# A change to a kernel

A Trainium2 kernel in raw Bass. Each change is traced through the code before it is run; then its result is given, and at the end why.

## The inputs

From the reference program:

~~~python
kernel_name = 'mk_seq_preln_d1_jaxref_r8_e30e4d'
~~~

The reference program's inputs, by name, type and shape:

~~~text
L0_attn_resid_stream: float32 [4, 1024, 128]
L0_attn_attn_mask: int32 [2, 256]
L0_attn_W_q: float32 [16, 128, 64]
L0_attn_W_k: float32 [16, 128, 64]
L0_attn_W_v: float32 [16, 128, 64]
L0_attn_W_o: float32 [16, 64, 128]
L0_attn_b_q: float32 [16, 64]
L0_attn_b_k: float32 [16, 64]
L0_attn_b_v: float32 [16, 64]
L0_attn_b_o: float32 [128]
L0_attn_ln_w: float32 [128]
L0_attn_ln_b: float32 [128]
L0_ffn_enc_W: float32 [128, 256]
L0_ffn_enc_b: float32 [256]
L0_ffn_s2c_W: float32 [256, 64]
L0_ffn_s2c_b: float32 [64]
L0_ffn_rW1: float32 [64, 64]
L0_ffn_rb1: float32 [64]
L0_ffn_rW2: float32 [64, 8]
L0_ffn_rb2: float32 [8]
L0_ffn_We1: float32 [8, 64, 128]
L0_ffn_be1: float32 [8, 128]
L0_ffn_We2: float32 [8, 128, 64]
L0_ffn_be2: float32 [8, 64]
L0_ffn_c2s_W: float32 [64, 256]
L0_ffn_c2s_b: float32 [256]
L0_ffn_dec_W: float32 [256, 128]
L0_ffn_dec_b: float32 [128]
L0_ffn_ln_g: float32 [128]
L0_ffn_ln_b: float32 [128]
~~~

## The kernel

This version passes the check below. Parts that the changes do not touch are left out, as marked.

~~~python
from contextlib import ExitStack
import numpy as np
import concourse.bass as bass
from concourse import mybir
F32 = mybir.dt.float32
F32R = mybir.dt.float32r
ACT = mybir.ActivationFunctionType
ALU = mybir.AluOpType
AXIS_X = mybir.AxisListType.X
P = 128
B, S, D = 4, 1024, 128
NH, DH = 16, 64
HP = NH // 2
STEPS = B * HP
QT = S // P
UNITS = 2 * QT
NT = B * S // P
CH = 512
NC = B * S // CH
TC = CH // P
HID, M, E = 256, 64, 8
HB = HID // P
LOW = 32
TR = 32
EPS = 1e-5
GSTEPS = 15
DMA = 16
SPREADS = 2
BIG = 3.0e38
RING = 4
def build_program(nc, a, out):
    with ExitStack() as ctx:
        def sb(name, shape, dt=F32):
            return ctx.enter_context(nc.sbuf_tensor(name, shape, dt))
        def sem(name):
            return ctx.enter_context(nc.semaphore(name))
        X = sb("X", [P, NT, D])
        xt_dram = nc.dram_tensor("xt_scratch", (P, B * S), F32, kind="Internal").ap()
        v_dram = nc.dram_tensor("v_scratch", (2, P, S), F32, kind="Internal").ap()
        gate_dram = nc.dram_tensor("gate_scratch", (2, E, CH), F32, kind="Internal").ap()
        rcp_dram = nc.dram_tensor("rcp_scratch", (2, 2, P // TR * TC, TR), F32, kind="Internal").ap()
        IDENT = sb("IDENT", [P, P])
        MASK = sb("MASK", [P, S])
        WO = sb("WO", [P, HP, D])
        WV = sb("WV", [P, NH, DH])
        BV = sb("BV", [P, NH * DH])
        BVT = sb("BVT", [P, HP])
        BO = sb("BO", [P, D])
        BQK = sb("BQK", [P, NH])
        BQKS = sb("BQKS", [P, 2])
        QKSCALE = sb("QKSCALE", [P, 1])
        LNW = sb("LNW", [P, 1])
        LNB = sb("LNB", [P, 1])
        EPST = sb("EPST", [P, 1])
        EPS4 = sb("EPS4", [P, 1])
        WQK, XTB = sb("WQK", [P, 2, P]), sb("XTB", [P, S])
        XW = sb("XW", [P, S])
        WF = sb("WF", [P, S + 2 * P], F32R)
        RAW = sb("RAW", [P, 4, CH])
        QS = sb("QS", [P, 2, S], F32R)
        KHP, KLP = (sb(name, [P, 2, 2, S], F32R) for name in ("KHP", "KLP"))
        KH, KL = ([x[:, i] for i in range(2)] for x in (KHP, KLP))
        V = sb("V", [P, QT, P])
        VR = sb("VR", [P, P // TR, QT, P])
        SSB = [sb(f"SSB{i}", [P, S]) for i in range(2)]
        PRS = sb("PRS", [P, 2 * (1 + 2 + 3 + 4) * P])
        PRL = [sb(f"PRL{i}", [P, S]) for i in range(RING)]
        NM = sb("NM", [P, 2 * UNITS])
        L = sb("L", [P, 2 * UNITS])
        RCP = sb("RCP", [P, 2, TR])
        RT = sb("RT", [P, 2, TR])
        RSB = sb("RSB", [P, 2, CH])
        OT = sb("OT", [P, CH])
        PTZ = sb("PTZ", [P, QT * 9 * P + 2 * CH + P])
        ZN = [PTZ[:, QT * 9 * P + i * CH:QT * 9 * P + (i + 1) * CH] for i in range(2)]
        def exps_of(n):
            w = (n // 2 + 1) * P
            if n >= UNITS // 2:
                return PRL[n % RING][:, 0:w]
            t = n // 2
            c0 = t * (t + 1) * P + n % 2 * w
            return PRS[:, c0:c0 + w]
        def turned_of(n):
            t, h = n // 2, n % 2
            w = (t + 1) * P
            r = t if h == 0 else QT - 1 - t
            c0 = r * 9 * P + h * (r + 1) * P
            return PTZ[:, c0:c0 + w]
        def turned_block(h, kt, j, rows):
            key = slice(kt * P + j * TR, kt * P + (j + 1) * TR)
            step = (9 + h) * P
            tiles = PTZ[rows, h * P:h * P + QT * step].rearrange("p (r c) -> p r c", c=step)
            if h == 0:
                return tiles[:, kt:QT, key]
            return tiles[:, 0:QT - kt, key][:, ::-1, :]
        NST = BV[:, 0:6 * NT].rearrange("p (t c) -> p t c", c=6)
        NMV = BV[:, 6 * NT:8 * NT].rearrange("p (t c) -> p t c", c=2)
        NSD, NRS, NVAR, NSD2, NRS2, NSCALE = (BV[:, (8 + i) * NT:(9 + i) * NT] for i in range(6))
        NY = [t.rearrange("p (t d) -> p t d", d=D) for t in (SSB[0][:, :], XW[:, :], PRL[3][:, :], RSB[:, :, :].rearrange("p g c -> p (g c)"))]
        XST = [XTB[:, :], PTZ[:, QT * 9 * P:QT * 9 * P + 2 * CH], XW[:, :], BV[:, :]]
        LOWER = sb("LOWER", [P, E, E])
        WE1_RAW = XTB[:, :].rearrange("p (e h) -> p e h", e=E)
        W2 = XW[:, 0:E * M].rearrange("p (e m) -> p e m", e=E)
        DECW = XW[:, 512:768].rearrange("p (m d) -> p m d", m=HB)
        C2SW = XW[:, 768:1024]
        wv = WV[:, :, :].rearrange("p h e -> p (h e)")
        ENCW = wv[:, 0:256]
        S2CW = wv[:, 256:512].rearrange("p (m c) -> p m c", m=HB)
        DECB = wv[:, 512:640]
        LNG = wv[:, 640:768]
        LNBB = wv[:, 768:896]
# ... lines 112 to 117 left out
        HIGH = KL[0][:, 0, :]
        HIGH1 = KL[0][:, 1, 0:P]
        ONES = BV[:, 128:256]
        FST = BV[:, 256:256 + 6 * NT].rearrange("p (t c) -> p t c", c=6)
        FMV = BV[:, 448:448 + 2 * NT].rearrange("p (t c) -> p t c", c=2)
        FSD, FRS = BV[:, 512:512 + NT], BV[:, 544:544 + NT]
        CH_ = [KH[0][:, i, 0:CH] for i in range(2)]
        CL_ = [KH[0][:, i, CH:S] for i in range(2)]
        tiled = lambda f: f.rearrange("p (t d) -> p t d", d=P)
        YF, YT = tiled(RAW[:, 0, :]), RAW[:, 1, :]
        ET = [RAW[:, 2 + i, :] for i in range(2)]
        C32, T1 = (V[:, i * TC:(i + 1) * TC, :].rearrange("p t d -> p (t d)") for i in range(2))
        O = PRS[:, 0:CH]
        small = lambda i, n=TC * E: PRS[:, CH + i:CH + i + n]
        per = lambda x: x.rearrange("p (t e) -> p t e", e=E)
        LG, LM, EX, PB, RK, G1 = (per(small(32 * i)) for i in range(6))
        MX, SUM, RSUM, GS, RG = (small(192 + 4 * i, TC) for i in range(5))
        GR, EQ = (PRS[:, 2 * CH + 256 * i:2 * CH + 256 * i + TC * E * E].rearrange("p (t e f) -> p t e f", e=E, f=E) for i in range(2))
        F = [PTZ[:, i * CH:(i + 1) * CH] for i in range(12)]
        H, OG, SMT = F[0:4], F[4:8], F[8:10]
        GE, GT = (PRS[:, 2 * CH + 512 + i * TC * E:2 * CH + 512 + (i + 1) * TC * E] for i in range(2))
        GATES = [VR[:, i * 2:i * 2 + 2, :, :].rearrange("p a t c -> p (a t c)").rearrange("p (e n) -> p e n", n=CH) for i in range(2)]
        DT, DD = tiled(F[10]), tiled(F[11])
        NRM, PRO, OUT = tiled(SSB[0][:, 0:CH]), tiled(SSB[0][:, CH:S]), tiled(SSB[1][:, 0:CH])
        ST2, MV2, SD2, RS2 = (sb("ST2", [P, TC, 6]), sb("MV2", [P, TC, 2]), sb("SD2", [P, TC]), sb("RS2", [P, TC]))
        SP_ = [ctx.enter_context(nc.psum_tensor(f"SPS{i}", [P, S], F32)) for i in range(2)]
        ZB = ctx.enter_context(nc.psum_tensor("ZB", [P, P // TR, CH], F32))
        TB, Z, MB = [ZB[:, 0, :], ZB[:, 1, :]], ZB[:, 2, :], ZB[:, 3, :]
        NB = [(SP_[0][:, 0:CH], SP_[0][:, CH:S]), (SP_[1][:, 0:CH], SP_[1][:, CH:S])]
        NB = [NB[0], (TB[0], TB[1]), (Z, MB), (TB[0], TB[1])]
        QKB = [MB, Z, SP_[1][:, 0:CH], SP_[1][:, CH:S]]
        GB = [SP_[0][:, 0:CH], SP_[0][:, CH:S]]
        WB = [Z, GB[0], GB[1], Z]
        A0, A1 = SP_[1][:, 0:CH], SP_[1][:, CH:S]
        wv_loaded = sem("wv_loaded"); wo_loaded = sem("wo_loaded"); bqk_loaded = sem("bqk_loaded")
        x_loaded = [sem(f"x_loaded{b}") for b in range(B)]
# ... lines 154 to 170 left out
        v_stored = [sem(f"v_stored{i}") for i in range(2)]
        v_early = sem("v_early"); v_late = sem("v_late")
        pv_done = sem("pv_done"); z_copied = sem("z_copied"); zn_done = sem("zn_done")
# ... lines 174 to 178 left out
        f_loaded = sem("f_loaded"); f_late = sem("f_late"); f_high = sem("f_high"); f_weights = sem("f_weights"); zeroed = sem("zeroed")
        f_sums = sem("f_sums"); f_biases = sem("f_biases")
        f_stats = sem("f_stats"); f_aggr = sem("f_aggr"); f_sd = sem("f_sd"); f_rs = sem("f_rs")
        f_centred = sem("f_centred"); f_y = sem("f_y")
        f_turned = sem("f_turned"); f_yt = sem("f_yt"); f_enc = sem("f_enc"); f_et = sem("f_et")
        f_s2c = sem("f_s2c"); f_c32 = sem("f_c32"); f_cl = sem("f_cl")
        f_r1 = sem("f_r1"); f_t1 = sem("f_t1"); f_lg = sem("f_lg"); gate_step = sem("gate_step"); f_ex = sem("f_ex")
        f_gates = sem("f_gates"); f_gt = sem("f_gt"); f_written = sem("f_written"); f_spread = sem("f_spread")
        f_h = sem("f_h"); f_relu = sem("f_relu"); f_w2 = sem("f_w2"); f_og = sem("f_og"); f_pairs = sem("f_pairs"); f_o = sem("f_o")
        f_c2s = sem("f_c2s"); f_smt = sem("f_smt"); f_dec = sem("f_dec")
        f_d = sem("f_d"); f_dt = sem("f_dt")
        g_stats = sem("g_stats"); g_aggr = sem("g_aggr"); g_sd = sem("g_sd"); g_rs = sem("g_rs"); g_y = sem("g_y")
        nrm_free = sem("nrm_free"); f_shifted = sem("f_shifted"); f_out = sem("f_out"); stored = sem("stored")
        lower_set = sem("lower_set")
        def wait(eng, s, value):
            if not isinstance(value, int) or value > 0:
                eng.wait_ge(s, value)
        block = ctx.enter_context(nc.Block())
        def each_step(eng, body):
            body(0, 0, 0, True, False)
            with eng.Fori(0, STEPS // 2 - 1) as j:
                body(j * 2 + 1, j, 1, False, False)
                body(j * 2 + 2, j + 1, 0, False, False)
            body(STEPS - 1, STEPS // 2 - 1, 1, False, True)
        FNORM = (slice(0, QT), slice(QT, NT - QT), slice(NT - QT, NT))
        NORM_TILES = (slice(0, QT), slice(QT, NT))
        def each_chunk(eng, body):
            body(0, 0, True, False)
            with eng.Fori(0, NC // 2 - 1) as j:
                body(j * 2 + 1, 1, False, False)
                body(j * 2 + 2, 0, False, False)
            body(NC - 1, 1, False, True)
        def spread_count(it):
            return (it + 1) * (SPREADS * DMA)
        def staged_count(it):
            return it * (3 * DMA) + 2 * DMA
        FFN_LOADS, FFN_LATE = 15, 12
        def stage_x(sp, it, c):
            part = bass.ds(((it // HP) % B) * S + c * CH, CH)
            if isinstance(it, int) and it == 2:
                sp.wait_ge(v_filled, 3 + c)
            else:
                sp.wait_ge(qk_filled, it * 4)
                sp.nop(nofuse=True)
            sp.dma_start(XTB[:, c * CH:(c + 1) * CH], xt_dram[:, part]).then_inc(x_staged[c], DMA)
        def stage_xv(sp, it):
            sp.wait_ge(v_filled, it * 2)
            sp.nop(nofuse=True)
            sp.dma_start(XW[:, :], xt_dram[:, bass.ds(((it // HP) % B) * S, S)]).then_inc(xv_staged, DMA)
        def stage(sp, it):
            pair = it % HP
            if not (isinstance(it, int) and it == 0):
                sp.wait_ge(qk_evac, it * 4)
                sp.nop(nofuse=True)
            sp.dma_start(WQK[:, :, 0:DH], a["W_q"][bass.ds(pair * 2, 2), :, :].rearrange("h d e -> d h e")).then_inc(staged, DMA)
            sp.dma_start(WQK[:, :, DH:P], a["W_k"][bass.ds(pair * 2, 2), :, :].rearrange("h d e -> d h e")).then_inc(staged, DMA)
            if not (isinstance(it, int) and it == 0):
                sp.dma_start(BQKS[:, :], BQK[:, bass.ds(pair * 2, 2)]).then_inc(staged, DMA)
        def spread(sp, it, par, c):
            part = slice(c * CH, (c + 1) * CH)
            sp.wait_ge(k_split, it * 4 + 2 * c + 2)
            for x in (KH[par], KL[par]):
                sp.dma_start(x[0:DH, :, part].bitcast(F32), x[DH:P, :, part].bitcast(F32)).then_inc(keys_spread[c], DMA)
        def store_v(sp, it, par):
            sp.wait_ge(v_evac, it * 2 + 2)
            sp.dma_start(v_dram[par], V[:, :, :].rearrange("p t c -> p (t c)")).then_inc(v_stored[par], DMA)
        def spread_v(sp, it, half, par, c):
            sp.wait_ge(v_stored[par], (half + 1) * DMA)
            sp.nop(nofuse=True)
            if not (isinstance(it, int) and it == 0):
                sp.wait_ge(pv_done, (it - 1) * QT + (c + 1) * TC)
            src = v_dram[par].rearrange("(j k) (t c) -> k j t c", k=TR, c=P)
            tiles = slice(c * TC, (c + 1) * TC)
            for i in range(P // TR):
                sp.dma_start(VR[i * TR:(i + 1) * TR, :, tiles, :], src[:, :, tiles, :]).then_inc((v_early, v_late)[c], DMA)
        def spread_sums(sp, it):
            sp.wait_ge(rcp_turned, it + 1)
            for h in range(2):
                sp.dma_start(rcp_dram[h].rearrange("g r c -> r g c"), RT[h:P:8, :, :]).then_inc(r_written, DMA)
            sp.wait_ge(r_written, it * (2 * DMA) + 2 * DMA)
            if isinstance(it, int) and it == STEPS - 1:
                sp.wait_ge(zn_done, it * 2)
            else:
                sp.wait_ge(q_split, it * 4 + 8)
            for h in range(2):
                sp.dma_start(RSB[h * DH:(h + 1) * DH, :, :], rcp_dram[h].rearrange("g r c -> g (r c)").partition_broadcast(DH)).then_inc(r_spread, DMA)
        @block.sync
        def _(sp):
            x_tiles = a["x"].rearrange("b (t p) d -> p (b t) d", p=P)
            def load_x(b):
                sp.dma_start(X[:, b * QT:(b + 1) * QT, :], x_tiles[:, b * QT:(b + 1) * QT, :]).then_inc(x_loaded[b], DMA)
# ... lines 270 to 282 left out
            def store_xt(b):
                sp.wait_ge(xt_ready, 2 * b + 2)
                sp.dma_start(xt_dram[:, b * S:(b + 1) * S], XST[b]).then_inc(xt_stored[b], DMA)
# ... lines 286 to 290 left out
            def body(it, half, par, first, last):
# ... lines 292 to 298 left out
                        stage_xv(sp, it + 1)
                    spread_sums(sp, it - 1)
                if not last:
                    stage(sp, it + 2)
                    spread(sp, it + 1, 1 - par, 0)
                    if first:
                        store_xt(1)
                        sp.wait_ge(xt_stored[0], DMA)
                    spread(sp, it + 1, 1 - par, 1)
                    if not first:
                        stage_x(sp, it + 2, 0)
                        stage_x(sp, it + 2, 1)
                spread_v(sp, it, half, par, 0)
                if first:
                    stage_x(sp, it + 2, 0)
                    stage_x(sp, it + 2, 1)
                if last:
                    load_experts()
                spread_v(sp, it, half, par, 1)
                if not last:
                    store_v(sp, it + 1, 1 - par)
                if first:
                    store_xt(2)
                    store_xt(3)
                    for b in range(1, B):
                        sp.wait_ge(xt_stored[b], DMA)
            col = lambda x: x.rearrange("(o p) -> p o", o=1)
            def load_router():
                sp.wait_ge(v_filled, STEPS * 2)
                sp.wait_ge(staged, staged_count(STEPS))
                sp.wait_ge(zeroed, 2)
                loads = [(ENCW, a["enc_W"]), (ENCB, a["enc_b"].rearrange("(m p) -> p m", p=P)),
                         (S2CW[:, :, 0:M], a["s2c_W"].rearrange("(m p) c -> p m c", p=P)),
# ... lines 332 to 339 left out
                for dst, src in loads:
                    sp.dma_start(dst, src, allow_slow_non_contiguous=True).then_inc(f_loaded, DMA)
                assert len(loads) == FFN_LOADS
            def load_experts():
                for c in range(2):
                    sp.wait_ge(x_staged[c], (STEPS - 1) * DMA)
                loads = [(WE1_RAW[r], a["We1"].rearrange("e m h -> m e h")) for r in (slice(0, M), slice(M, P))] + \
                        [(RW2[0:M], a["rW2"]), (RB2, a["rb2"].partition_broadcast(P)),
                         (BE1, a["be1"].rearrange("e h -> h e")),
                         (W2, a["We2"].rearrange("e h m -> h e m")),
                         (C2SW[0:M], a["c2s_W"]), (C2SW[M:P], a["c2s_W"]),
                         (BE2[0:M], a["be2"].rearrange("(p h) m -> h m p", h=2)[0]),
                         (BE2[M:P], a["be2"].rearrange("(p h) m -> h m p", h=2)[1]),
                         (LNG, a["ln_g"].partition_broadcast(P)), (LNBB, a["ln_b2"].partition_broadcast(P))]
                for dst, src in loads:
                    sp.dma_start(dst, src, allow_slow_non_contiguous=True).then_inc(f_late, DMA)
                assert len(loads) == FFN_LATE
            each_step(sp, body)
            spread_sums(sp, STEPS - 1)
            out_tiles = out.rearrange("b (t p) d -> p (b t) d", p=P)
            def store(c):
                sp.wait_ge(f_out, c + 1)
                sp.nop(nofuse=True)
                sp.dma_start(out_tiles[:, bass.ds(c * TC, TC), :], OUT).then_inc(stored, DMA)
            def spread_gates(c, par):
                sp.wait_ge(f_gt, c + 1)
                sp.nop(nofuse=True)
                sp.dma_start(gate_dram[par].rearrange("e (t i c) -> i (e t) c", t=TC, c=TR), GT).then_inc(f_written, DMA)
                sp.wait_ge(f_written, c * DMA + DMA)
                sp.nop(nofuse=True)
                for h in range(2):
                    sp.dma_start(GATES[par][h * M:(h + 1) * M],
                                 gate_dram[par].rearrange("(p h) n -> h p n", h=2)[h].partition_broadcast(M)).then_inc(f_spread, DMA)
            sp.wait_ge(pv_done, STEPS * QT)
            spread_gates(0, 0)
            def chunk(c, par, first, last):
                if not last:
                    if not first:
                        sp.wait_ge(f_og, c * 4)
                        sp.nop(nofuse=True)
                    spread_gates(c + 1, 1 - par)
                if not first:
                    store(c - 1)
            each_chunk(sp, chunk)
            store(NC - 1)
            sp.wait_ge(stored, NC * DMA + DMA)
        def split_q(gp, it, s):
            h, c = s % 2, s // 2
            part = slice(c * CH, (c + 1) * CH)
            q, high = RAW[0:DH, s, :], QS[0:DH, h, part]
            gp.wait_ge(qk_evac, it * 4 + s + 1)
            if not (isinstance(it, int) and it == 0):
                gp.wait_ge(s_filled, (it - 1) * UNITS + UNITS // 2 + c * (UNITS // 2))
            gp.nop(nofuse=True)
            gp.tensor_copy(high, q).then_inc(q_rounded, 1)
            gp.wait_ge(q_rounded, it * 4 + s + 1)
            gp.tensor_tensor(QS[DH:P, h, part], q, high.bitcast(F32), ALU.subtract).then_inc(q_split, 1)
        def split_k(gp, it, par, s):
            h, c = s % 2, s // 2
            part = slice(c * CH, (c + 1) * CH)
            k, high = RAW[DH:P, s, :], KH[par][DH:P, h, part]
            gp.wait_ge(qk_evac, it * 4 + s + 1)
            gp.nop(nofuse=True)
            gp.tensor_copy(high, k).then_inc(k_rounded, 1)
            gp.wait_ge(k_rounded, it * 4 + s + 1)
            gp.tensor_tensor(KL[par][DH:P, h, part], k, high.bitcast(F32), ALU.subtract).then_inc(k_split, 1)
        def divide(gp, it, g):
            gp.wait_ge(z_copied, it * 2 + 2)
            gp.wait_ge(r_spread, it * (2 * DMA) + 2 * DMA)
            gp.nop(nofuse=True)
            z = ZN[g].rearrange("p (t i r) -> p i t r", i=P // TR, r=TR)
            gp.tensor_tensor(z, z, RSB[:, g, :].rearrange("p (i t r) -> p i t r", t=TC, r=TR), ALU.mult).then_inc(zn_done, 1)
        def add_out(gp, it, g):
            gp.wait_ge(out_copied, it * 2 + g + 1)
            xs = X[:, bass.ds((it // HP) * QT + g * TC, TC), :]
            gp.tensor_tensor(xs, xs, OT[:, :].rearrange("p (t d) -> p t d", d=D), ALU.add).then_inc(out_evac, 1)
        @block.gpsimd
        def _(gp):
# ... lines 418 to 430 left out
            gp.wait_ge(scale_set, 4)
            gp.tensor_scalar(BQK[:, :], BQK[:, :], QKSCALE[:, 0:1], None, ALU.mult).then_inc(pool_const, 1)
            for s in (0, 1):
                split_q(gp, 0, s)
# ... lines 435 to 442 left out
            t = slice((B - 1) * QT, B * QT)
            gp.tensor_tensor(NY[B - 1], X[:, t, :], NMV[:, t, 0:1].broadcast_to([P, QT, D]), ALU.subtract).then_inc(ln_centred, 1)
            gp.wait_ge(ln_centred, 1)
            gp.tensor_tensor(NY[B - 1], NY[B - 1], NSCALE[:, t].unsqueeze(2).broadcast_to([P, QT, D]), ALU.mult).then_inc(ln_y3, 1)
            gp.wait_ge(ln_y3, 1)
            def norm_in(c, k):
                wait(gp, f_turned, k)
                gp.tensor_tensor(YF, X[:, bass.ds(c * TC, TC), :],
                                 FMV[:, bass.ds(c * TC, TC), 0:1].broadcast_to([P, TC, D]), ALU.subtract).then_inc(f_centred, 1)
                gp.wait_ge(f_centred, k + 1)
                gp.tensor_tensor(YF, YF, FRS[:, bass.ds(c * TC, TC)].unsqueeze(2).broadcast_to([P, TC, D]), ALU.mult).then_inc(f_y, 1)
            def low_halves():
                gp.wait_ge(f_high, 2)
                gp.tensor_tensor(RW1[M:P], RW1_RAW[M:P], HIGH1[M:P].bitcast(F32), ALU.subtract).then_inc(f_weights, 1)
                gp.wait_ge(f_high, 4)
                gp.tensor_tensor(WF[M:P, 0:S], XTB[M:P, :], HIGH[M:P].bitcast(F32), ALU.subtract).then_inc(f_weights, 1)
            def body(it, half, par, first, last):
                if last:
                    gp.wait_ge(f_loaded, FFN_LOADS * DMA)
                    for w in (ENCB, C2SB, S2CW, DECW):
                        gp.tensor_scalar(w, w, 0.5, None, ALU.mult).then_inc(f_weights, 1)
                    gp.wait_ge(f_rs, 1)
                    norm_in(0, 0)
# ... lines 466 to 487 left out
                if first:
                    gp.wait_ge(bias_ready, 1)
                    for b in range(B):
# ... lines 491 to 494 left out
                        gp.tensor_tensor(X[:, b * QT:(b + 1) * QT, :], X[:, b * QT:(b + 1) * QT, :],
                                         BO[:, :].unsqueeze(1).broadcast_to([P, QT, D]), ALU.add).then_inc(bo_added, 1)
                    gp.wait_ge(bo_added, B)
            each_step(gp, body)
            def finish(c):
                gp.wait_ge(g_y, c + 1)
                gp.tensor_tensor(PRO, NRM, LNG.unsqueeze(1).broadcast_to([P, TC, D]), ALU.mult).then_inc(nrm_free, 1)
                gp.wait_ge(nrm_free, c + 2)
                gp.wait_ge(stored, (c + 1) * DMA)
                gp.nop(nofuse=True)
                gp.tensor_tensor(OUT, PRO, LNBB.unsqueeze(1).broadcast_to([P, TC, D]), ALU.add).then_inc(f_shifted, 1)
                gp.wait_ge(f_shifted, c + 1)
                gp.tensor_tensor(OUT, OUT, X[:, bass.ds(c * TC, TC), :], ALU.add).then_inc(f_out, 1)
            norm_in(1, 1)
            gp.wait_ge(f_y, 2)
# ... lines 510 to 513 left out
            add_out(gp, STEPS - 1, 0)
            add_out(gp, STEPS - 1, 1)
            gp.wait_ge(exp_done, STEPS * UNITS)
            gp.memset(PRO[:, 0, 0:1], 0.0).then_inc(nrm_free, 1)
            gp.memset(OUT[:, 0, 0:1], 0.0).then_inc(stored, DMA)
            gp.wait_ge(f_rs, 2)
            def sum_pairs(c):
                for i in (1, 2):
                    gp.wait_ge(f_og, c * 4 + i + 1)
                    wait(gp, f_pairs, c * 2 + i - 1)
                    gp.nop(nofuse=True)
                    gp.tensor_tensor(OG[0], OG[0], OG[i], ALU.add).then_inc(f_pairs, 1)
                gp.wait_ge(f_og, c * 4 + 4)
                gp.wait_ge(f_pairs, c * 2 + 2)
                gp.nop(nofuse=True)
                gp.tensor_tensor(O, OG[0], OG[3], ALU.add).then_inc(f_o, 1)
            def chunk(c, par, first, last):
                if not last:
                    norm_in((c + 2) % NC, c + 2)
                sum_pairs(c)
                if first:
                    gp.wait_ge(f_rs, 3)
                if not first:
                    finish(c - 1)
            each_chunk(gp, chunk)
            finish(NC - 1)
        def turn_norm(pe, b):
            for r in range(2):
                if b < B - 1:
                    pe.wait_ge(ln_y, 2 * b + r + 1)
                else:
                    pe.wait_ge(ln_y3, 1)
                for k in range(TC):
                    last = pe.transpose(NB[b][r][:, k * P:(k + 1) * P], NY[b][:, r * TC + k, :], IDENT[:, :])
                last.then_inc(xt_turned, 1)
        def side(x, it):
            if isinstance(it, int):
                return x[:, it % 2]
            if len(x.shape) == 4:
                return x[:, bass.ds(it % 2, 1)].rearrange("p o a b -> p (o a) b")
            return x[:, bass.ds(it % 2, 1)].rearrange("p o a -> p (o a)")
        def pe_qk(pe, it, s, bank):
            h, c = s % 2, s // 2
            pe.matmul(bank, WQK[:, h, :], XTB[:, c * CH:(c + 1) * CH], start=True, stop=True).then_inc(qk_filled, 1)
        def pe_v(pe, it, s, bank):
            xt = XTB if isinstance(it, int) and it < 2 else XW
            for k in range(TC):
                t = s * TC + k
                last = pe.matmul(bank[:, k * P:(k + 1) * P], xt[:, t * P:(t + 1) * P],
                                 WV[:, bass.ds((it % HP) * 2, 2), :].rearrange("p h e -> p (h e)"), start=True, stop=True)
            last.then_inc(v_filled, 1)
        def pe_scores(pe, it, n):
            t, h = n // 2, n % 2
            w = (t + 1) * P
            q, kh, kl = QS[:, h, t * P:(t + 1) * P], side(KHP, it)[:, h, :], side(KLP, it)[:, h, :]
            for c0 in range(0, w, CH):
                wc = max(min(CH, w - c0), 256)
                pe.matmul(SP_[n % 2][:, c0:c0 + wc], q, kh[:, c0:c0 + wc], start=True, stop=False)
                last = pe.matmul(SP_[n % 2][:, c0:c0 + wc], q, kl[:, c0:c0 + wc], start=False, stop=True)
            last.then_inc(s_filled, 1)
        def pe_values(pe, it, *blocks):
            for kt in blocks:
                if kt == 0:
                    pe.wait_ge(turned, it * UNITS + UNITS)
                    pe.wait_ge(v_early, it * (4 * DMA) + 4 * DMA)
                if kt == TC:
                    pe.wait_ge(v_late, it * (4 * DMA) + 4 * DMA)
                for j in range(P // TR):
                    for i in range(P // TR):
                        rows = slice(i * TR, (i + 1) * TR)
                        for h in range(2):
                            last = pe.matmul(ZB[h * DH:(h + 1) * DH, i, kt * TR:QT * TR], VR[rows, j, kt, h * DH:(h + 1) * DH],
                                             turned_block(h, kt, j, rows), start=(kt == 0 and j == 0),
                                             stop=(kt == QT - 1 and j == P // TR - 1))
                last.then_inc(pv_done, 1)
        def pe_out(pe, it, g, bank):
            pe.wait_ge(zn_done, it * 2 + g + 1)
            for i in range(TC):
                last = pe.matmul(bank[:, i * P:(i + 1) * P], ZN[g][:, i * P:(i + 1) * P],
                                 WO[:, bass.ds(it % HP, 1), :].rearrange("p o d -> p (o d)"), start=True, stop=True)
            last.then_inc(out_filled, 1)
        def pe_bias(pe):
            pe.wait_ge(wo_loaded, 3 * DMA)
            pe.wait_ge(xt_ready, 2 * B)
            for p in range(HP):
                last = pe.matmul(TB[0][:, 0:D], BVT[:, p:p + 1].broadcast_to([P, P]), WO[:, p, :], start=(p == 0), stop=(p == HP - 1))
            last.then_inc(bias_filled, 1)
        def pe_step(pe, it, first, last):
            def scores(*units):
                for n in units:
                    if n in (0, UNITS // 2):
                        c = n // (UNITS // 2)
                        pe.wait_ge(keys_spread[c], spread_count(it))
                        pe.wait_ge(q_split, it * 4 + 2 * c + 2)
                    wait(pe, s_masked, it * UNITS + n - 1)
                    pe_scores(pe, it, n)
# ... lines 610 to 624 left out
            def v_of(s):
                if last:
                    return
                if first:
                    pe.wait_ge(xt_ready, 6)
                else:
                    pe.wait_ge(z_copied, it * 2 - 1)
                    if s == 0:
                        pe.wait_ge(xv_staged, it * DMA)
                pe_v(pe, it + 1, s, ZB[:, 2 + s, :])
            def values(*blocks):
                if first:
                    return
                if blocks[0] == 0:
                    if last:
                        pe.wait_ge(out_copied, it * 2 - 2)
                        pe.wait_ge(v_evac, it * 2 + 2)
                    else:
                        pe.wait_ge(qk_evac, it * 4 + 8)
                pe_values(pe, it - 1, *blocks)
            def out_of(g):
                if not first:
                    pe_out(pe, it - 1, g, TB[g])
# ... lines 648 to 689 left out
        def pe_norm_turn(pe, k):
            pe.wait_ge(f_y, k + 1)
            wait(pe, f_t1, k)
            for i in range(TC):
                last = pe.transpose(A0[:, i * P:(i + 1) * P], YF[:, i, :], IDENT[:, :])
            last.then_inc(f_turned, 1)
        def pe_encode(pe, c):
            pe.wait_ge(f_yt, c + 1)
            wait(pe, gate_step, c * GSTEPS - GSTEPS + 1)
            for m, bank in ((0, A1), (1, A0)):
                pe.matmul(bank, ENCW[:, m * P:(m + 1) * P], YT, start=True, stop=True).then_inc(f_enc, 1)
        def pe_cont(pe, c):
            pe.wait_ge(f_et, c * 2 + 2)
            for m in range(HB):
                last = pe.matmul(A1, S2CW[:, m, :], ET[m], start=(m == 0), stop=(m == HB - 1))
            last.then_inc(f_s2c, 1)
        def pe_router(pe, c, par):
            pe.wait_ge(f_cl, c + 1)
            pe.matmul(A0, RW1, CH_[par], start=True, stop=False)
            pe.matmul(A0, RW1, CL_[par], start=False, stop=True).then_inc(f_r1, 1)
        def pe_logits(pe, c):
            pe.wait_ge(f_t1, c + 1)
            for k in range(TC):
                last = pe.matmul(A1[:, k * E:(k + 1) * E], T1[:, k * P:(k + 1) * P], RW2, start=True, stop=True)
            last.then_inc(f_lg, 1)
        def pe_hidden(pe, c, par, e):
            wait(pe, f_relu, c * E + e - 1)
            pe.matmul(TB[e % 2][:, :], WE1[:, e, :], CH_[par], start=True, stop=False)
            pe.matmul(TB[e % 2][:, :], WE1[:, e, :], CL_[par], start=False, stop=True).then_inc(f_h, 1)
        def pe_experts(pe, c, p):
            pe.wait_ge(f_relu, c * E + 2 * p + 2)
            wait(pe, f_og, c * 4 + (0, -2, -1, 1)[p])
            for h in range(2):
                last = pe.matmul(WB[p][h * M:(h + 1) * M, :], W2[:, 2 * p + h, :], H[(2 * p + h) % 4], start=True, stop=True)
            last.then_inc(f_w2, 1)
        def pe_c2s(pe, c, m, bank=MB):
            if m == 0:
                pe.wait_ge(f_o, c + 1)
            elif bank is MB:
                pe.wait_ge(f_smt, c * 2 + 1)
            pe.matmul(bank[:, :], C2SW[:, m * P:(m + 1) * P], O, start=True, stop=True).then_inc(f_c2s, 1)
        def pe_decode(pe, c):
            pe.wait_ge(f_smt, c * 2 + 2)
            for k in range(TC):
                for m in range(HB):
                    last = pe.matmul(MB[:, k * P:(k + 1) * P], SMT[m][:, k * P:(k + 1) * P], DECW[:, m, :], start=(m == 0), stop=(m == HB - 1))
            last.then_inc(f_dec, 1)
# ... lines 737 to 813 left out
        def dve_turn(v, it, n, after=False):
            v.wait_ge(exp_done, it * UNITS + n + 1)
            if n % 2 == 0 and after:
                v.wait_ge(pv_done, (it - 1) * QT + n // 2 + 1)
            v.transpose(turned_of(n), exps_of(n)).then_inc(turned, 1)
        def dve_reciprocal(v, it, par):
            v.wait_ge(exp_done, it * UNITS + UNITS)
            sums = RCP[:, :, :].rearrange("p g (t s) -> p g t s", t=TC)[:, :, :, 0:2]
            v.reciprocal(sums, L[:, par * UNITS:(par + 1) * UNITS].rearrange("p (g t h) -> p g t h", g=2, h=2)).then_inc(rcp_done, 1)
            v.wait_ge(rcp_done, it + 2)
            v.transpose(RT[:, :, :].rearrange("p g c -> p (g c)"), RCP[:, :, :].rearrange("p g c -> p (g c)")).then_inc(rcp_turned, 1)
        def dve_bias(v):
            v.wait_ge(bias_filled, 1)
            v.tensor_tensor(BO[:, :], BO[:, :], TB[0][:, 0:D], ALU.add).then_inc(bias_ready, 1)
        def dve_biases(v):
            v.wait_ge(f_sums, 1)
            v.tensor_tensor(DECB, DECB, GB[0][:, 0:D], ALU.add).then_inc(f_biases, 1)
            v.tensor_tensor(S2CB, S2CB, GB[0][:, D:D + 1], ALU.add).then_inc(f_biases, 1)
        def f_norm_stats(v, tiles):
            for t in tiles:
                v.bn_stats(FST[:, t, :], X[:, t, :]).then_inc(f_stats, 1)
            for t in tiles:
                v.wait_ge(f_stats, t + 1)
                v.bn_aggr(FMV[:, t, :], FST[:, t, :]).then_inc(f_aggr, 1)
        def f_norm_scale(v, i):
            v.wait_ge(f_sd, i + 1)
            v.reciprocal(FRS[:, FNORM[i]], FSD[:, FNORM[i]]).then_inc(f_rs, 1)
        def dve_mask(v, it, par, n):
            w = (n // 2 + 1) * P
            v.wait_ge(s_filled, it * UNITS + n + 1)
            wait(v, exp_done, it * UNITS + n - 1)
            v.nop(nofuse=True)
            v.tensor_tensor_reduce(out=SSB[n % 2][:, 0:w], in0=SP_[n % 2][:, 0:w], in1=MASK[:, S - w:S], scale=1.0, scalar=BIG,
                                   op0=ALU.add, op1=ALU.min, accum_out=NM[:, par * UNITS + n:par * UNITS + n + 1]).then_inc(s_masked, 1)
        def norm_stats(v, b):
            v.wait_ge(x_loaded[b], DMA)
            for k in range(b * QT, (b + 1) * QT):
                v.bn_stats(NST[:, k, :], X[:, k, :]).then_inc(ln_stats, 1)
            for k in range(b * QT, (b + 1) * QT):
                v.wait_ge(ln_stats, k + 1)
                v.bn_aggr(NMV[:, k, :], NST[:, k, :]).then_inc(ln_aggr, 1)
        def norm_scale(v, i, t):
            def step(op, n):
                op.then_inc(ln_step, 1)
                v.wait_ge(ln_step, i * 5 + n)
            v.wait_ge(ln_sd, 2 * i + 2)
            step(v.reciprocal(NRS[:, t], NSD[:, t]), 1)
            step(v.tensor_tensor(NVAR[:, t], NMV[:, t, 1], NRS[:, t], ALU.mult), 2)
            v.tensor_tensor(NVAR[:, t], NVAR[:, t], NRS[:, t], ALU.mult).then_inc(ln_step, 1)
            v.wait_ge(ln_sd, 2 * i + 3)
            step(v.reciprocal(NRS2[:, t], NSD2[:, t]), 4)
            step(v.tensor_tensor(NSCALE[:, t], NRS[:, t], NRS2[:, t], ALU.mult), 5)
        def norm_apply(v, b):
            for k in range(QT):
                t = b * QT + k
                op = v.tensor_scalar(NY[b][:, k, :], X[:, t, :], NMV[:, t, 0:1], NSCALE[:, t:t + 1], ALU.subtract, ALU.mult)
                if k % TC == TC - 1:
                    op.then_inc(ln_y, 1)
        def norm_late(v, b):
            t = slice(b * QT, (b + 1) * QT)
            v.tensor_tensor(NY[b], X[:, t, :], NMV[:, t, 0:1].broadcast_to([P, QT, D]), ALU.subtract).then_inc(ln_shifted, 1)
            v.wait_ge(ln_shifted, b)
            v.tensor_tensor(NY[b], NY[b], NSCALE[:, t].unsqueeze(2).broadcast_to([P, QT, D]), ALU.mult).then_inc(ln_y, 2)
        def dve_step(v, it, half, par, first, last):
            def mask(n):
                dve_mask(v, it, par, n)
            def turn(*units):
                for n in units:
                    dve_turn(v, it, n, not first)
            def turn_back(n):
                if not first:
                    dve_turn(v, it - 1, n)
            def back():
                if not first:
                    dve_reciprocal(v, it - 1, 1 - par)
# ... lines 889 to 934 left out
        def gates_1(v, c):
            v.wait_ge(f_lg, c + 1)
            s = c * GSTEPS
            v.tensor_tensor(LG, per(A1[:, 0:TC * E]), RB2.unsqueeze(1).broadcast_to([P, TC, E]), ALU.add).then_inc(gate_step, 1)
            v.wait_ge(gate_step, s + 1)
            v.tensor_reduce(MX, LG, AXIS_X, ALU.max).then_inc(gate_step, 1)
            v.wait_ge(gate_step, s + 2)
            v.tensor_tensor(LM, LG, MX.unsqueeze(2).broadcast_to([P, TC, E]), ALU.subtract).then_inc(gate_step, 1)
        def gates_2(v, c, beside):
            s = c * GSTEPS + 3
# ... lines 945 to 947 left out
            def step(op, n):
                op.then_inc(gate_step, 1)
                if n in beside:
                    beside[n]()
                v.wait_ge(gate_step, s + n)
# ... lines 953 to 967 left out
        def dve_low(v, c, par):
            v.wait_ge(f_c32, c * 2 + 2)
            v.tensor_tensor(CL_[par], C32, CH_[par].bitcast(F32), ALU.subtract).then_inc(f_cl, 1)
        def dve_gate(v, c, par, p):
            v.wait_ge(f_w2, c * 4 + p + 1)
            if p == 0:
                v.wait_ge(f_spread, c * (2 * DMA) + 2 * DMA)
                wait(v, f_o, c)
            v.nop(nofuse=True)
            v.scalar_tensor_tensor(OG[p], WB[p], BE2[:, p:p + 1], GATES[par][:, p, :], ALU.add, ALU.mult).then_inc(f_og, 1)
        def dve_decoded(v, c):
            v.wait_ge(f_dec, c + 1)
            v.tensor_tensor(DD, tiled(MB[:, :]), DECB.unsqueeze(1).broadcast_to([P, TC, D]), ALU.add).then_inc(f_d, 1)
        def dve_out_stats(v, c):
            v.wait_ge(f_dt, c + 1)
            for k in range(TC):
                v.bn_stats(ST2[:, k, :], DT[:, k, :]).then_inc(g_stats, 1)
            for k in range(TC):
                v.wait_ge(g_stats, c * TC + k + 1)
                v.nop(nofuse=True)
                v.bn_aggr(MV2[:, k, :], ST2[:, k, :]).then_inc(g_aggr, 1)
        def dve_out_norm(v, c):
            v.wait_ge(g_sd, c + 1)
            v.reciprocal(RS2[:, :], SD2[:, :]).then_inc(g_rs, 1)
            v.wait_ge(g_rs, c + 1)
            v.wait_ge(nrm_free, c + 1)
            for k in range(TC):
                last = v.tensor_scalar(NRM[:, k, :], DT[:, k, :], MV2[:, k, 0:1], RS2[:, k:k + 1], ALU.subtract, ALU.mult)
            last.then_inc(g_y, 1)
        @block.vector
        def _(v):
# ... lines 999 to 1007 left out
            for s in range(2):
# ... lines 1009 to 1011 left out
                v.wait_ge(k_rounded, s + 1)
                v.tensor_tensor(KL[0][DH:P, s, 0:CH], k, high.bitcast(F32), ALU.subtract).then_inc(k_split, 1)
            norm_stats(v, 2)
            norm_stats(v, 3)
            norm_scale(v, 1, NORM_TILES[1])
            v.wait_ge(pool_const, 2)
            def body(it, half, par, first, last):
                dve_step(v, it, half, par, first, last)
                if first:
                    v.wait_ge(xt_stored[1], DMA)
# ... lines 1022 to 1032 left out
            def chunk(c, par, first, last):
# ... lines 1034 to 1042 left out
                if first:
                    v.wait_ge(out_evac, STEPS * 2 + 1)
                    f_norm_stats(v, range(NT - QT, NT))
                else:
                    dve_out_stats(v, c - 1)
                if not last:
                    gates_2(v, c + 1, {})
                dve_gate(v, c, par, 3)
                if first:
                    f_norm_scale(v, 2)
                else:
                    dve_out_norm(v, c - 1)
            each_chunk(v, chunk)
            dve_decoded(v, NC - 1)
            dve_out_stats(v, NC - 1)
            dve_out_norm(v, NC - 1)
        def norm_out(act, b):
            for r in range(2):
                act.wait_ge(xt_turned, 2 * b + r + 1)
                act.activation(XST[b][:, r * CH:(r + 1) * CH], NB[b][r], ACT.Identity,
                               bias=LNB[:, 0:1], scale=LNW[:, 0:1]).then_inc(xt_ready, 1)
        def act_qk(act, it, s, bias, bank):
            h, c = s % 2, s // 2
            act.wait_ge(qk_filled, it * 4 + s + 1)
            if not (isinstance(it, int) and it == 0):
                act.wait_ge(q_split, (it - 1) * 4 + s + 1)
                act.wait_ge(k_split, (it - 1) * 4 + s + 1)
                act.nop(nofuse=True)
            act.activation(RAW[:, s, :], bank, ACT.Identity, bias=bias[:, h:h + 1], scale=QKSCALE[:, 0:1]).then_inc(qk_evac, 1)
        def weight_halves(act, r):
            raw, high, stack = ((XTB[:, :], HIGH, WF[:, 0:S]), (RW1_RAW, HIGH1, RW1))[r // 2]
            if r % 2 == 0:
                act.activation(high, raw, ACT.Copy).then_inc(f_high, 1)
            else:
                act.activation(stack[0:M], raw[0:M], ACT.Copy).then_inc(f_high, 1)
        def f_deviations(act, i):
            act.wait_ge(f_aggr, FNORM[i].stop)
            act.activation(FSD[:, FNORM[i]], FMV[:, FNORM[i], 1], ACT.Sqrt, bias=EPST[:, 0:1]).then_inc(f_sd, 1)
        def act_exp(act, it, par, n):
            w = (n // 2 + 1) * P
            col = par * UNITS + n
            act.wait_ge(s_masked, it * UNITS + n + 1)
            wait(act, turned, it * UNITS + (n + 1 - RING if n >= UNITS // 2 + RING else n + 1 + RING - UNITS if n >= UNITS // 2 else n + 1 - UNITS))
            act.activation(exps_of(n), SSB[n % 2][:, 0:w], ACT.Exp, bias=NM[:, col:col + 1], scale=-1.0,
                           accum_out=L[:, col:col + 1]).then_inc(exp_done, 1)
        def act_v(act, it, s, bank):
            act.wait_ge(v_filled, it * 2 + s + 1)
            act.activation(V[:, s * TC:(s + 1) * TC, :], bank.rearrange("p (t d) -> p t d", d=P), ACT.Copy).then_inc(v_evac, 1)
        def act_z(act, it, k):
            banks = slice(2 - k * 2, 4 - k * 2)
            act.wait_ge(pv_done, it * QT + QT)
            act.activation(PTZ[:, QT * 9 * P:QT * 9 * P + 2 * CH].rearrange("p (q i r) -> p i q r", i=P // TR, r=TR)[:, banks],
                           ZB[:, banks, 0:QT * TR].rearrange("p i (q r) -> p i q r", r=TR), ACT.Copy).then_inc(z_copied, 1)
        def act_out(act, it, g, bank):
            act.wait_ge(out_filled, it * 2 + g + 1)
            act.wait_ge(out_evac, it * 2 + g + 1)
            act.activation(OT[:, :], bank, ACT.Copy).then_inc(out_copied, 1)
        def act_step(act, it, half, par, first, last):
            def exps_to(n0, n1):
                for n in range(n0, n1):
                    act_exp(act, it, par, n)
            def qk(s):
                if not last:
                    act_qk(act, it + 1, s, BQKS, ZB[:, (s + 2) % 4, :])
            def out_of(g):
                if not first:
                    act_out(act, it - 1, g, TB[g])
            def v_of(s):
                if not last:
                    if s == 0:
                        act.wait_ge(v_stored[par], (half + 1) * DMA)
                    act_v(act, it + 1, s, ZB[:, 2 + s, :])
            if first:
# ... lines 1116 to 1154 left out
        def _(act):
            act.wait_ge(scale_set, 4)
            act.activation(NSD2[:, 0:1], EPST[:, 0:1], ACT.Sqrt).then_inc(ln_sd, 1)
            def norm_deviations(i, t):
                act.wait_ge(ln_aggr, t.stop)
                act.activation(NSD[:, t], NMV[:, t, 1], ACT.Sqrt, bias=EPST[:, 0:1]).then_inc(ln_sd, 1)
                act.wait_ge(ln_step, i * 5 + 3)
                act.activation(NSD2[:, t], NVAR[:, t], ACT.Sqrt, bias=EPST[:, 0:1]).then_inc(ln_sd, 1)
# ... lines 1163 to 1171 left out
            def body(it, half, par, first, last):
                act_step(act, it, half, par, first, last)
            each_step(act, body)
            def turn_of(k):
                act.wait_ge(f_turned, k + 1)
                act.activation(YT, A0, ACT.Copy).then_inc(f_yt, 1)
            def encoded(c):
                for m, bank in ((0, A1), (1, A0)):
                    act.wait_ge(f_enc, c * 2 + m + 1)
                    act.activation(ET[m], bank, ACT.Tanh, bias=ENCB[:, m:m + 1], scale=0.5).then_inc(f_et, 1)
            def cont(c, par):
                act.wait_ge(f_s2c, c + 1)
                wait(act, f_cl, c)
                act.activation(C32, A1, ACT.Identity, bias=S2CB).then_inc(f_c32, 1)
                act.activation(CH_[par], A1, ACT.Identity, bias=S2CB).then_inc(f_c32, 1)
            def routed(c):
                act.wait_ge(f_r1, c + 1)
                act.activation(T1, A0, ACT.Tanh, bias=RB1).then_inc(f_t1, 1)
            def exps(c):
                act.wait_ge(gate_step, c * GSTEPS + 3)
                act.activation(EX, LM, ACT.Exp).then_inc(f_ex, 1)
            def hidden(c, e):
                act.wait_ge(f_h, c * E + e + 1)
                wait(act, f_w2, c * 4 + e // 2 - 1)
                act.activation(H[e % 4], TB[e % 2][:, :], ACT.Relu, bias=BE1[:, e:e + 1]).then_inc(f_relu, 1)
            def out_hidden(c, m, bank=MB):
                act.wait_ge(f_c2s, c * 2 + m + 1)
                act.activation(SMT[m], bank[:, :], ACT.Tanh, bias=C2SB[:, m:m + 1], scale=0.5).then_inc(f_smt, 1)
            def decoded(c):
                act.wait_ge(f_d, c + 1)
                act.activation(DT, DD, ACT.Tanh, scale=0.5).then_inc(f_dt, 1)
            def out_deviation(c):
                act.wait_ge(g_aggr, (c + 1) * TC)
                act.activation(SD2[:, :], MV2[:, :, 1], ACT.Sqrt, bias=EPS4[:, 0:1]).then_inc(g_sd, 1)
# ... lines 1206 to 1258 left out
_NAMES = {
# ... lines 1260 to 1266 left out
def kernel(**inputs):
# ... lines 1268 to 1271 left out
    for short, name in _NAMES.items():
        arr = np.ascontiguousarray(inputs[name])
        arrays[f"in_{short}"] = arr
        args[short] = nc.dram_tensor(f"in_{short}", arr.shape, mybir.dt.from_np(arr.dtype), kind="ExternalInput").ap()
    out = nc.dram_tensor("out_x", (B, S, D), F32, kind="ExternalOutput").ap()
# ... lines 1277 to 1280 left out
~~~

## The check

Each version is built for the chip and then run in the instruction-level simulator with its race detector on. The run must end, and the outputs must be finite and agree with the reference within bounds. A version can fail by a data race, a semaphore race, a deadlock, NaN or inf, wrong values, a read of memory that it has not written, or a refusal by the build. The simulator fills memory that was never written with NaN and refuses most reads of bytes that still belong to an earlier tile.

## Change 1, to the kernel above

~~~diff
--- before.py
+++ after.py
@@ -138,6 +138,7 @@
         GE, GT = (PRS[:, 2 * CH + 512 + i * TC * E:2 * CH + 512 + (i + 1) * TC * E] for i in range(2))
         GATES = [VR[:, i * 2:i * 2 + 2, :, :].rearrange("p a t c -> p (a t c)").rearrange("p (e n) -> p e n", n=CH) for i in range(2)]
         DT, DD = tiled(F[10]), tiled(F[11])
+        LAST = tiled(F[0])
         NRM, PRO, OUT = tiled(SSB[0][:, 0:CH]), tiled(SSB[0][:, CH:S]), tiled(SSB[1][:, 0:CH])
         ST2, MV2, SD2, RS2 = (sb("ST2", [P, TC, 6]), sb("MV2", [P, TC, 2]), sb("SD2", [P, TC]), sb("RS2", [P, TC]))
         SP_ = [ctx.enter_context(nc.psum_tensor(f"SPS{i}", [P, S], F32)) for i in range(2)]
@@ -188,7 +189,7 @@
         f_c2s = sem("f_c2s"); f_smt = sem("f_smt"); f_dec = sem("f_dec")
         f_d = sem("f_d"); f_dt = sem("f_dt")
         g_stats = sem("g_stats"); g_aggr = sem("g_aggr"); g_sd = sem("g_sd"); g_rs = sem("g_rs"); g_y = sem("g_y")
-        nrm_free = sem("nrm_free"); f_shifted = sem("f_shifted"); f_out = sem("f_out"); stored = sem("stored")
+        nrm_free = sem("nrm_free"); f_shifted = sem("f_shifted"); f_out = sem("f_out"); stored = sem("stored"); xb_added = sem("xb_added"); f_scaled = sem("f_scaled"); f_last = sem("f_last")
         lower_set = sem("lower_set")
         def wait(eng, s, value):
             if not isinstance(value, int) or value > 0:
@@ -251,6 +252,13 @@
             tiles = slice(c * TC, (c + 1) * TC)
             for i in range(P // TR):
                 sp.dma_start(VR[i * TR:(i + 1) * TR, :, tiles, :], src[:, :, tiles, :]).then_inc((v_early, v_late)[c], DMA)
+        def spread_v_piece(sp, i):
+            it, t = STEPS - 1, slice(i * 2, i * 2 + 2)
+            sp.wait_ge(v_stored[1], STEPS // 2 * DMA)
+            sp.wait_ge(pv_done, (it - 1) * QT + i * 2 + 2)
+            src = v_dram[1].rearrange("(j k) (t c) -> k j t c", k=TR, c=P)
+            for r in range(P // TR):
+                sp.dma_start(VR[r * TR:(r + 1) * TR, :, t, :], src[:, :, t, :]).then_inc((v_early, v_late)[i // 2], DMA)
         def spread_sums(sp, it):
             sp.wait_ge(rcp_turned, it + 1)
             for h in range(2):
@@ -308,15 +316,18 @@
                     if not first:
                         stage_x(sp, it + 2, 0)
                         stage_x(sp, it + 2, 1)
+                if last:
+                    spread_v_piece(sp, 0)
+                    load_experts()
+                    for i in (1, 2, 3):
+                        spread_v_piece(sp, i)
+                    return
                 spread_v(sp, it, half, par, 0)
                 if first:
                     stage_x(sp, it + 2, 0)
                     stage_x(sp, it + 2, 1)
-                if last:
-                    load_experts()
                 spread_v(sp, it, half, par, 1)
-                if not last:
-                    store_v(sp, it + 1, 1 - par)
+                store_v(sp, it + 1, 1 - par)
                 if first:
                     store_xt(2)
                     store_xt(3)
@@ -381,8 +392,11 @@
                 if not first:
                     store(c - 1)
             each_chunk(sp, chunk)
-            store(NC - 1)
-            sp.wait_ge(stored, NC * DMA + DMA)
+            for i in range(2):
+                sp.wait_ge(f_last, i + 1)
+                t = (NC - 1) * TC + i * 2
+                sp.dma_start(out_tiles[:, t:t + 2, :], LAST[:, i * 2:i * 2 + 2, :]).then_inc(stored, DMA)
+            sp.wait_ge(stored, (NC + 2) * DMA)
         def split_q(gp, it, s):
             h, c = s % 2, s // 2
             part = slice(c * CH, (c + 1) * CH)
@@ -523,6 +537,8 @@
                     wait(gp, f_pairs, c * 2 + i - 1)
                     gp.nop(nofuse=True)
                     gp.tensor_tensor(OG[0], OG[0], OG[i], ALU.add).then_inc(f_pairs, 1)
+                if isinstance(c, int) and c == NC - 1:
+                    return
                 gp.wait_ge(f_og, c * 4 + 4)
                 gp.wait_ge(f_pairs, c * 2 + 2)
                 gp.nop(nofuse=True)
@@ -536,7 +552,8 @@
                 if not first:
                     finish(c - 1)
             each_chunk(gp, chunk)
-            finish(NC - 1)
+            gp.wait_ge(f_turned, NC)
+            gp.tensor_tensor(YF, X[:, (NC - 1) * TC:NC * TC, :], LNBB.unsqueeze(1).broadcast_to([P, TC, D]), ALU.add).then_inc(xb_added, 1)
         def turn_norm(pe, b):
             for r in range(2):
                 if b < B - 1:
@@ -575,9 +592,11 @@
             for kt in blocks:
                 if kt == 0:
                     pe.wait_ge(turned, it * UNITS + UNITS)
-                    pe.wait_ge(v_early, it * (4 * DMA) + 4 * DMA)
-                if kt == TC:
-                    pe.wait_ge(v_late, it * (4 * DMA) + 4 * DMA)
+                if isinstance(it, int) and it == STEPS - 1:
+                    if kt % 2 == 0:
+                        pe.wait_ge((v_early, v_late)[kt // TC], (it + 1 + kt // 2 % 2) * (4 * DMA))
+                elif kt % TC == 0:
+                    pe.wait_ge((v_early, v_late)[kt // TC], it * (4 * DMA) + 4 * DMA)
                 for j in range(P // TR):
                     for i in range(P // TR):
                         rows = slice(i * TR, (i + 1) * TR)
@@ -1053,9 +1072,24 @@
                 else:
                     dve_out_norm(v, c - 1)
             each_chunk(v, chunk)
+            v.wait_ge(f_og, NC * 4)
+            v.wait_ge(f_pairs, NC * 2)
+            v.tensor_tensor(O, OG[0], OG[3], ALU.add).then_inc(f_o, 1)
             dve_decoded(v, NC - 1)
             dve_out_stats(v, NC - 1)
-            dve_out_norm(v, NC - 1)
+            v.wait_ge(f_dt, NC)
+            for k in range(TC):
+                v.wait_ge(g_aggr, (NC - 1) * TC + k + 1)
+                v.scalar_tensor_tensor(DD[:, k, :], DT[:, k, :], MV2[:, k, 0:1], LNG, ALU.subtract, ALU.mult).then_inc(f_scaled, 1)
+            v.wait_ge(g_sd, NC)
+            v.reciprocal(RS2[:, :], SD2[:, :]).then_inc(g_rs, 1)
+            v.wait_ge(g_rs, NC)
+            v.wait_ge(xb_added, 1)
+            for k in range(TC):
+                v.wait_ge(f_scaled, k + 1)
+                op = v.scalar_tensor_tensor(LAST[:, k, :], DD[:, k, :], RS2[:, k:k + 1], YF[:, k, :], ALU.mult, ALU.add)
+                if k % 2:
+                    op.then_inc(f_last, 1)
         def norm_out(act, b):
             for r in range(2):
                 act.wait_ge(xt_turned, 2 * b + r + 1)
~~~

### Trace

1. The hunks, in order.
- New name `LAST = tiled(F[0])`, the bytes `PTZ[:, 0:CH]`, which are also `H[0]`.
- Semaphores `xb_added`, `f_scaled`, `f_last` are added.
- New `spread_v_piece(sp, i)`: VR tiles 2i and 2i+1 of step 31, on `v_early` for i = 0, 1 and on `v_late` for i = 2, 3.
- The SP body in the last step runs piece 0, `load_experts`, pieces 1, 2, 3, then returns.
- The SP tail replaces `store(NC - 1)` with two half stores from `LAST`.
- `sum_pairs` on GpSimd skips the last O add for c = 7. `finish(NC - 1)` becomes a write of `YF = X + LNBB`.
- `pe_values` takes four waits for step 31.
- The Vector tail gets the O add, a fused norm into `DD`, and `LAST`.

2. Constants: STEPS = 32, QT = 8, TC = 4, NC = 8, DMA = 16. `LAST` is a view of PTZ, so no space is added.

3. `spread_v_piece`, the WAR on VR. Piece i waits `pv_done` for 30*8 + 2i + 2: 242, 244, 246, 248. `pe_values(pe, it - 1, ...)` for step 30 raises `pv_done` to 240 + kt + 1 after block kt, so 242 means blocks 0 and 1 are read and tiles 0 and 1 are free. Piece 3 at 248 frees tiles 6 and 7. The overwrite is ordered for all four. The source is `v_dram[1]`, and `v_stored[1]` for 16*16 = 256 matches the old `(half + 1) * DMA` with half = 15.

4. `load_experts` now comes after `pv_done` 242 as before 244? Under the old order it followed `spread_v(..., 0)`, which waited for 244. So it may start two blocks earlier. Its printed destinations are XTB, XW and parts of WV. `x_staged[c]` for 31*16 includes the stage for it + 2 = 32, which waited `qk_filled` 128, so XTB's step-31 matmuls are done. V of step 31 was computed from XW and WV and is already stored under `v_stored[1]`. The locations of RW2, RB2, BE1 and BE2 are left out. Pieces 1 to 3 sit behind the `x_staged` waits, which depend only on earlier work, so no cycle is visible.

5. Counts on `v_early`. Steps 0 to 30 each issue four DMAs on it from `spread_v(..., 0)`: 31*64 = 1984. Piece 0 brings 64 more (2048) and piece 1 another 64 (2112). The PE wait `(it + 1 + kt // 2 % 2) * (4 * DMA)` gives 2048 for kt = 0, 2112 for kt = 2, and on `v_late` 2048 for kt = 4 and 2112 for kt = 6. All totals can be reached. For step 30 (int, not 31) the `elif` branch gives 30*64 + 64 = 1984, right.

6. Question: can the wait for 2048 be met by increments of piece 1 rather than piece 0? Between the two pieces SP waits only for `x_staged[c]`, `v_stored[1]` and `pv_done` 244. None depends on piece 0's completion. `pv_done` 244 comes from step 30's block 3. The PE's wait for 2048 belongs to step 31's values and follows `pe.wait_ge(turned, it * UNITS + UNITS)`, after step 30's blocks on that queue. So piece 1 can be issued and in flight before the PE takes the 2048 wait.

7. Is there an order between DMAs of one issuing queue? The Trainium skill's page "DMA: Bandwidth & Descriptors" says that completion is not FIFO per issuing engine, and that with two DMAs in flight on one semaphore the later one's early engine completions can fill the count of the earlier. Here eight DMAs give +16 each from 1984, and any mixture that sums to 64 releases kt = 0. For instance 60 from piece 0 and 4 from piece 1 reach 2048 while part of piece 0 is unwritten. The PE would then read `VR[rows, j, 0, ...]` with bytes still arriving.

8. Was that shape present before? The old `spread_v(it + 1, ..., 0)` waited `pv_done` it*8 + 4, which follows the PE's own `v_early` wait for step it. So at most four DMAs, all awaited together, were ever outstanding. The new code is the first use with a partial wait. The same holds for `v_late`: pieces 2 and 3 wait only for 246 and 248, both of step 30, while the PE wait for 2048 at kt = 4 belongs to step 31. The fault exists twice.

9. Tail stores. `stored` starts with 16 from the memset, seven `store` calls add 112, the halves add 32: 160 = (8 + 2)*16. The last intermediate wait, in `finish(6)`, is for 7*16 = 112, and the halves come after `f_last`. `f_last` follows the last chunk on Vector and SP takes it after `store(6)`, which needs `f_out` 7, hence after `finish(6)`'s waits. This count is sound.

10. O add on Vector: `f_og` 32 and `f_pairs` 16 are both waited. `sum_pairs(7)` still makes two pair adds, so 16 is reached. `f_o` 7 was waited in `dve_gate` with p == 0 of chunk 7, so the eighth increment is ordered after the seventh. `pe_c2s` needs 8. That closes the handover.

11. `YF` on GpSimd after `f_turned` 8. GpSimd's `norm_in((c + 2) % NC, c + 2)` runs with k = 8 at c = 6. Whether the PE turns k = 8 is in the left-out part of its `chunk`. If it did, the wait for 8 would be one short. This stays open and carries no weight in the verdict.

12. Fused norm. `DD` is rewritten after `f_dt` 8, so ScalarE has read it. The value is (DT − mean)*LNG, then *RS2 + (X + LNBB), which equals the former result. `g_aggr` 28 + k + 1 precedes the mean read, `g_rs` 8 precedes RS2, `f_scaled` k + 1 precedes each DD read, `xb_added` precedes YF. All operands are SBUF fp32 from partition 0. `LAST` overwrites `H[0]`, last read by expert 4; `f_w2` 32, waited by `dve_gate(v, 7, ..., 3)`, covers it. `f_last` reaches 1 at k = 1 and 2 at k = 3. Its increment on k = 1 also has to cover k = 0 of the same engine; completion on the strict FIFO Vector queue is the form `dve_out_norm` also uses, and this is a minor matter beside step 8.

13. Weighing. Arithmetic, counts and liveness come out right in the printed code. The fault is the shared semaphore: the PE waits for 2048 on `v_early` (and on `v_late`) while two pieces may be in flight with nothing ordering the second after that wait. It is present on the structure of the program rather than on one lucky schedule, and step 31's values precede the whole tail. The race detector is expected to report a wait that different increments can meet.

Verdict before the run: it fails with a semaphore race (chance of passing: 10 in 100).

### Result

The version failed with a semaphore race.

~~~text
SemaphoreRace: PE (I-2087) waits for semaphore $146 v_early >= 2048, which can be met by SP (I-361) (incremented it to 2000), SP (I-362) (incremented it to 2016), SP (I-363) (incremented it to 2032), SP (I-364) (incremented it to 2048) and also by SP (I-381) (incremented it to 2064), SP (I-382) (incremented it to 2080), SP (I-383) (incremented it to 2096), SP (I-384) (incremented it to 2112): on hardware the wait may pass after either.
~~~

## Trying a fix

Steps 6 to 8 found it: I-361 to I-364 are piece 0 (`v_early` to 2048), I-381 to I-384 piece 1 (to 2112), and PE I-2087 is the `kt == 0` wait. Pieces 2 and 3 repeat it on `v_late`. Each second piece needs its own semaphore.

~~~diff
--- before.py
+++ after.py
@@ -172,4 +172,5 @@
         v_stored = [sem(f"v_stored{i}") for i in range(2)]
         v_early = sem("v_early"); v_late = sem("v_late")
+        v_piece = (v_early, sem("v_piece1"), v_late, sem("v_piece3"))
         pv_done = sem("pv_done"); z_copied = sem("z_copied"); zn_done = sem("zn_done")
         bias_filled = sem("bias_filled"); bias_ready = sem("bias_ready")
@@ -259,5 +260,5 @@
             src = v_dram[1].rearrange("(j k) (t c) -> k j t c", k=TR, c=P)
             for r in range(P // TR):
-                sp.dma_start(VR[r * TR:(r + 1) * TR, :, t, :], src[:, :, t, :]).then_inc((v_early, v_late)[i // 2], DMA)
+                sp.dma_start(VR[r * TR:(r + 1) * TR, :, t, :], src[:, :, t, :]).then_inc(v_piece[i], DMA)
         def spread_sums(sp, it):
             sp.wait_ge(rcp_turned, it + 1)
@@ -595,5 +596,5 @@
                 if isinstance(it, int) and it == STEPS - 1:
                     if kt % 2 == 0:
-                        pe.wait_ge((v_early, v_late)[kt // TC], (it + 1 + kt // 2 % 2) * (4 * DMA))
+                        pe.wait_ge(v_piece[kt // 2], (it + 1) * (4 * DMA) if kt % TC == 0 else 4 * DMA)
                 elif kt % TC == 0:
                     pe.wait_ge((v_early, v_late)[kt // TC], it * (4 * DMA) + 4 * DMA)
~~~

Pieces 0 and 2 end `v_early` and `v_late` at exactly 2048; pieces 1 and 3 each reach 64 on a semaphore of their own, so no wait has a spare increment. Pieces 0 and 2 are issued after step 30's waits for 1984. Two more semaphores are needed, likely within the 256 on the core, of which some are reserved. The open risk is `YF`: if left-out PE code also turns k = 8, the wait for `f_turned` 8 is too low by itself, and a data race could follow unless another wait orders that turn. Chance of passing: 76 in 100.

The patched version passed the check.

The run confirms that the race is gone on both semaphores, and no further fault showed; the patched version was not run on a chip. The patch cures the fault and keeps all four pieces and their overlap, at the price of two semaphores. "Each second piece needs its own semaphore" is too strong: issuing it after the PE's wait for the first, or after SP has itself waited for the first piece's full count, would also meet the rule. The forecast's risk about `YF` was a guess at left-out PE code.

## Why change 1 failed

An increment that a wait did not count, and that could stand in for one it counted, is safe only when it is ordered after that wait, or after the increments that the wait counted; piece 1 had neither order. The rule is settled from the tools' source, and the skill's DMA page gives the mechanism named in step 7. Before the change, `spread_v` for the next step waited for a `pv_done` count that follows the PE's wait for the current step.

By that page, a chip could go wrong too: the matmuls could read VR tiles still holding step 30's values (not run).

The trace in hindsight. The verdict before the run was right. Steps 5 to 7 decided it, and they hold. Step 8's second instance, on `v_late`, is not named by the message, but follows from the same lines; the patched version mends it too.

Step 4 partly rests on left-out buffer locations and step 11 on the PE's unseen `chunk`. Both pieces of code are unchanged in the patched version, and the simulator reported no fault in them there.

To carry over. When one group of DMAs on a semaphore is split into pieces with intermediate waits, check that each later piece is issued after the consumer's wait for the earlier one or after the earlier piece's increments have all arrived, or give it a semaphore of its own. Waiting for the buffer's previous readers does not by itself give either order.
